# A change to a kernel

A Trainium2 kernel in Tile for eight cores. Each change is traced through the code before it is run; then its result is given, and at the end why.

## The inputs

From the reference program:

~~~python
kernel_name = 'mk_seq_preln_d1_jaxref_r4_fa48b6'
_drawn_inputs = setup_float32
def setup_float32(seed: int=0):
    np.random.seed(seed)
    _w = jnp.asarray
    def _L0_attn_setup():
        import jax, jax.numpy as jnp
        import numpy as np
        H = 16
        W = 128
        NEG = -1000000000.0
        key = jax.random.key(0)
        k1, k2 = jax.random.split(key)
        x = jax.random.normal(k1, (4, 1024, 256), dtype=jnp.float32)
        w_qkv = jax.random.normal(k2, (256, 768), dtype=jnp.float32) * 0.02
        return {'x': x, 'w_qkv': w_qkv}
    _L0_attn_in = _L0_attn_setup()
    def _L0_ffn_setup():
        import jax, jax.numpy as jnp
        import numpy as np
        ALPHA = 1.702
        LIMIT = 7.0
        K = 2
        key = jax.random.key(0)
        ks = jax.random.split(key, 4)
        B, S, H, E, I = (1, 256, 256, 8, 256)
        return {'hidden_states': jax.random.normal(ks[0], (B, S, H), jnp.float32), 'router_weight': jax.random.normal(ks[1], (E, H), jnp.float32), 'router_bias': jnp.zeros((E,), jnp.float32), 'gate_up_proj': jax.random.normal(ks[2], (E, H, 2 * I), jnp.float32) * 0.02, 'gate_up_bias': jnp.zeros((E, 2 * I), jnp.float32), 'down_proj': jax.random.normal(ks[3], (E, I, H), jnp.float32) * 0.02, 'down_bias': jnp.zeros((E, H), jnp.float32)}
    _L0_ffn_in = _L0_ffn_setup()
    _d = {'L0_attn_x': _L0_attn_in['x'], 'L0_attn_w_qkv': _L0_attn_in['w_qkv'], 'L0_ffn_router_weight': _L0_ffn_in['router_weight'], 'L0_ffn_router_bias': _L0_ffn_in['router_bias'], 'L0_ffn_gate_up_proj': _L0_ffn_in['gate_up_proj'], 'L0_ffn_gate_up_bias': _L0_ffn_in['gate_up_bias'], 'L0_ffn_down_proj': _L0_ffn_in['down_proj'], 'L0_ffn_down_bias': _L0_ffn_in['down_bias']}
    _x0 = _d['L0_attn_x']
    _d['L0_attn_x'] = jax.random.normal(jax.random.fold_in(jax.random.key(0), 1), (32, 512, 256), dtype=_x0.dtype)
    del _x0
    return _d
def setup_float32(seed=0):
    import zlib
    import numpy as np
    out = dict(_drawn_inputs(seed))
    spreads = {'L0_ffn_router_bias': (0.0, 2.0),
     'L0_ffn_gate_up_bias': (0.0, 0.439),
     'L0_ffn_down_bias': (0.0, 0.1)}
    factors = {'L0_attn_w_qkv': 2.871}
    for name, (base, spread) in spreads.items():
        noise = np.random.default_rng([zlib.crc32(name.encode()), seed]).standard_normal(out[name].shape)
        drawn = base * np.exp(spread * noise) if base else spread * noise
        out[name] = jnp.asarray(drawn.astype(out[name].dtype))
    for name, factor in factors.items():
        out[name] = (out[name] * factor).astype(out[name].dtype)
    return out
def setup_inputs():
    return {k: jnp.asarray(v).astype(jnp.bfloat16) for k, v in setup_float32(0).items()}
~~~

## The kernel

This version passes the check below. Parts that the changes do not touch are left out, as marked.

~~~python
import math
import ml_dtypes
import numpy as np
from concourse import bass, mybir
from concourse.libnrt import PhysicalAddress
from concourse.replica_groups import get_dma_mask_from_physical, logical_to_physical_core_id
BF = mybir.dt.bfloat16
FP16 = mybir.dt.float16
F32 = mybir.dt.float32
I32 = mybir.dt.int32
U32 = mybir.dt.uint32
U16 = mybir.dt.uint16
ACT = mybir.ActivationFunctionType
OP = mybir.AluOpType
AX = mybir.AxisListType
POOL = mybir.EngineType.Pool
NSEQ = 4
L = 512
NT = L // 128
D = 256
H = 16
NE = 8
BLOCKS = [[0, 1], [2, 3]]
NB = len(BLOCKS)
TS = 128
GT = 6
MAXB = max(len(b) for b in BLOCKS)
EPS = 1e-5
ALPHA = 1.702
LIMIT = 7.0
GLU_LIMIT = ALPHA * LIMIT / (1 + math.exp(-ALPHA * LIMIT))
SAFE = (1e-30, 1e20)
def input_shard_spec():
    return {}
def _consts():
# ... lines 36 to 42 left out
    groups = {
        "b": (np.float32, {
# ... lines 45 to 48 left out
            "iota": np.tile(p, (128, 1)),
            "iota8": np.tile(np.arange(8), (128, 1)),
        }),
        "h": (np.float32, {"spread": spread.reshape(128, 1024)}),
        "f": (np.float32, {
            "par": np.stack([(p // 16) % 2 == 0, (p // 16) % 2 == 1], 1),
            "iota8f": np.tile(np.arange(8), (128, 1)),
            "tstart": np.tile(np.arange(2 * MAXB * NT + NE - 1) * TS, (128, 1)),
# ... lines 57 to 68 left out
def _phys(logical):
    return PhysicalAddress.from_phys(logical_to_physical_core_id(logical))
def plain(tc, ins, out):
    nc = tc.nc
    V, PE, A = nc.vector, nc.tensor, nc.scalar
# ... lines 74 to 76 left out
        tc.psum_pool(name="fp", bufs=2) as fp,
    ):
        def const(v, name):
            src = nc.inline_tensor(np.ascontiguousarray(v).astype(ml_dtypes.bfloat16))
            t = fw.tile(list(v.shape), BF, name=name)
            nc.sync.dma_start(out=t[:], in_=src[:, :])
            return t
        ident, ones = const(np.eye(128), "f_ident"), const(np.ones((1, 128)), "f_ones")
        iota8 = const(np.tile(np.arange(8.0), (128, 1)), "f_iota8")
        wqkv = fw.tile([128, 2, 768], BF, name="f_wqkv")
        nc.sync.dma_start(out=wqkv[:], in_=ins["L0_attn_w_qkv"][:, :].rearrange("(k p) f -> p k f", p=128))
        gu = fw.tile([128, 2, NE, 512], BF, name="f_gu")
        dn = fw.tile([128, 2, NE, D], BF, name="f_dn")
# ... lines 90 to 93 left out
        gub, dnb = fw.tile([1, NE, 512], BF, name="f_gub"), fw.tile([1, NE, D], BF, name="f_dnb")
        nc.sync.dma_start(out=gub[:], in_=ins["L0_ffn_gate_up_bias"][:, :].rearrange("(o e) f -> o e f", o=1))
        nc.sync.dma_start(out=dnb[:], in_=ins["L0_ffn_down_bias"][:, :].rearrange("(o e) f -> o e f", o=1))
        rb, rw = fw.tile([1, NE], BF, name="f_rb"), fw.tile([128, D], BF, name="f_rw")
# ... lines 98 to 100 left out
        rwT = fw.tile([128, 2, NE], BF, name="f_rwT")
        pt = fp.tile([128, 2, 128], BF, name="f_pr", tag="t")
        for k in range(2):
            PE.transpose(pt[:, k], rw[:, k * 128 : (k + 1) * 128], ident[:])
        V.tensor_copy(out=rwT[:], in_=pt[:, :, 0:NE])
        def normed_T(src, name):
            st, mv = fs.tile([128, NT, 6], F32, name="f_st"), fs.tile([128, NT, 2], F32, name="f_mv")
            xh = fs.tile([128, NT, D], BF, name="f_xh")
            res = fs.tile([128, 2, L], BF, name=name)
            sd = fs.tile([128, NT, 1], F32, name="f_sd")
            for t in range(NT):
                V.bn_stats(out=st[:, t], in_=src[:, t])
                V.bn_aggr(out=mv[:, t], in_=st[:, t])
            V.tensor_scalar(out=sd[:], in0=mv[:, :, 1:2], scalar1=EPS, scalar2=None, op0=OP.add)
            A.activation(out=sd[:], in_=sd[:], func=ACT.Sqrt)
            V.reciprocal(out=sd[:], in_=sd[:])
            for t in range(NT):
                V.tensor_scalar(
                    out=xh[:, t], in0=src[:, t], scalar1=mv[:, t, 0:1], scalar2=sd[:, t], op0=OP.subtract, op1=OP.mult
                )
                pt = fp.tile([128, 2, 128], BF, name="f_pt", tag="t")
                for k in range(2):
                    PE.transpose(pt[:, k], xh[:, t, k * 128 : (k + 1) * 128], ident[:])
                V.tensor_copy(out=res[:, :, t * 128 : (t + 1) * 128], in_=pt[:])
            return res
        with tc.For_i(0, nseq, 1) as i:
            x = fs.tile([128, NT, D], BF, name="f_x")
            nc.sync.dma_start(out=x[:], in_=x_in[bass.ds(i, 1)].rearrange("o (t p) d -> p (o t) d", p=128))
            xT = normed_T(x, "f_xT")
            v = fs.tile([128, NT, D], BF, name="f_v")
            for t in range(NT):
                pv = fp.tile([128, D], F32, name="f_pv", tag="a")
                for k in range(2):
                    PE.matmul(pv[:], xT[:, k, t * 128 : (t + 1) * 128], wqkv[:, k, 512:768], start=k == 0, stop=k == 1)
                V.tensor_copy(out=v[:, t], in_=pv[:])
            x1 = fs.tile([128, NT, D], F32, name="f_x1")
            V.tensor_copy(out=x1[:], in_=x[:])
            for h in range(H):
                qk = fs.tile([16, 2, L], BF, name="f_qk")
                for o in range(2):
                    pq = fp.tile([16, L], F32, name="f_pq", tag="a")
                    for k in range(2):
                        c = o * 256 + h * 16
                        PE.matmul(pq[:], wqkv[:, k, c : c + 16], xT[:, k], start=k == 0, stop=k == 1)
                    V.tensor_copy(out=qk[:, o], in_=pq[:])
                for n in range(NT):
                    k0, k1 = max(n - 1, 0), min(n + 2, NT)
                    w = (k1 - k0) * 128
                    sc = fp.tile([128, 384], F32, name="f_sc", tag="s")
                    PE.matmul(sc[:, 0:w], qk[:, 0, n * 128 : (n + 1) * 128], qk[:, 1, k0 * 128 : k1 * 128], start=True, stop=True)
                    mx = fs.tile([128, 1], F32, name="f_mx")
                    V.reduce_max(out=mx[:], in_=sc[:, 0:w], axis=AX.X)
                    V.tensor_scalar(out=mx[:], in0=mx[:], scalar1=-0.25, scalar2=None, op0=OP.mult)
                    pe = fs.tile([128, 384], BF, name="f_pe")
                    A.activation(out=pe[:, 0:w], in_=sc[:, 0:w], func=ACT.Exp, bias=mx[:], scale=0.25)
                    sm = fs.tile([128, 1], F32, name="f_sm")
                    V.reduce_sum(out=sm[:], in_=pe[:, 0:w], axis=AX.X)
                    V.reciprocal(out=sm[:], in_=sm[:])
                    pt = fp.tile([128, 3, 128], BF, name="f_pp", tag="t")
                    pT = fs.tile([128, 3, 128], BF, name="f_pT")
                    for j in range(k1 - k0):
                        PE.transpose(pt[:, j], pe[:, j * 128 : (j + 1) * 128], ident[:])
                    V.tensor_copy(out=pT[:, 0 : k1 - k0], in_=pt[:, 0 : k1 - k0])
                    pa = fp.tile([128, 16], F32, name="f_pa", tag="a")
                    for j in range(k1 - k0):
                        PE.matmul(pa[:], pT[:, j], v[:, k0 + j, h * 16 : (h + 1) * 16], start=j == 0, stop=j == k1 - k0 - 1)
                    o = x1[:, n, h * 16 : (h + 1) * 16]
                    V.scalar_tensor_tensor(out=o, in0=pa[:], scalar=sm[:], in1=o, op0=OP.mult, op1=OP.add)
            x2T = normed_T(x1, "f_x2T")
            pw = fs.tile([128, NT, NE], F32, name="f_pw")
            for t in range(NT):
                tok = slice(t * 128, (t + 1) * 128)
                pl = fp.tile([128, NE], F32, name="f_pl", tag="a")
                for k in range(2):
                    PE.matmul(pl[:], x2T[:, k, tok], rwT[:, k], start=k == 0, stop=False)
                PE.matmul(pl[:], ones[:], rb[:], start=False, stop=True)
                lg, top = fs.tile([128, NE], F32, name="f_lg"), fs.tile([128, 8], F32, name="f_top")
                idx, idf = fs.tile([128, 8], U32, name="f_idx"), fs.tile([128, 8], F32, name="f_idf")
# ... lines 179 to 182 left out
                nm, ev = fs.tile([128, 1], F32, name="f_nm"), fs.tile([128, 8], F32, name="f_ev")
                V.tensor_scalar(out=nm[:], in0=top[:, 0:1], scalar1=-1.0, scalar2=None, op0=OP.mult)
                A.activation(out=ev[:], in_=top[:], func=ACT.Exp, bias=nm[:])
                V.reduce_sum(out=nm[:], in_=ev[:], axis=AX.X)
                V.reciprocal(out=nm[:], in_=nm[:])
                V.tensor_scalar(out=ev[:], in0=ev[:], scalar1=nm[:], scalar2=None, op0=OP.mult)
                w2 = fs.tile([128, NE], F32, name="f_w2")
# ... lines 190 to 194 left out
            for t in range(NT):
                tok = slice(t * 128, (t + 1) * 128)
                for e in range(NE):
                    pg = fp.tile([128, 512], F32, name="f_pg", tag="s")
                    for k in range(2):
                        PE.matmul(pg[:], x2T[:, k, tok], gu[:, k, e], start=k == 0, stop=False)
                    PE.matmul(pg[:], ones[:], gub[:, e], start=False, stop=True)
                    gate, sg, up = (fs.tile([128, D], F32, name=f"f_{q}") for q in ("gate", "sg", "up"))
                    ac = fs.tile([128, D], BF, name="f_ac")
                    V.tensor_scalar(out=gate[:], in0=pg[:, 0:256], scalar1=LIMIT, scalar2=None, op0=OP.min)
                    A.activation(out=sg[:], in_=gate[:], func=ACT.Sigmoid, scale=ALPHA)
                    V.tensor_tensor(out=gate[:], in0=gate[:], in1=sg[:], op=OP.mult)
                    V.tensor_scalar(out=up[:], in0=pg[:, 256:512], scalar1=-LIMIT, scalar2=LIMIT, op0=OP.max, op1=OP.min)
                    V.scalar_tensor_tensor(out=ac[:], in0=up[:], scalar=1.0, in1=gate[:], op0=OP.add, op1=OP.mult)
                    pt = fp.tile([128, 2, 128], BF, name="f_pc", tag="t")
                    acT = fs.tile([128, 2, 128], BF, name="f_acT")
                    for k in range(2):
                        PE.transpose(pt[:, k], ac[:, k * 128 : (k + 1) * 128], ident[:])
                    V.tensor_copy(out=acT[:], in_=pt[:])
                    py = fp.tile([128, D], F32, name="f_py", tag="a")
                    for k in range(2):
                        PE.matmul(py[:], acT[:, k], dn[:, k, e], start=k == 0, stop=False)
                    PE.matmul(py[:], ones[:], dnb[:, e], start=False, stop=True)
                    V.scalar_tensor_tensor(out=x1[:, t], in0=py[:], scalar=pw[:, t, e : e + 1], in1=x1[:, t], op0=OP.mult, op1=OP.add)
            ob = fs.tile([128, NT, D], BF, name="f_ob")
            V.tensor_copy(out=ob[:], in_=x1[:])
            nc.sync.dma_start(out=out[bass.ds(i, 1)].rearrange("o (t p) d -> p (o t) d", p=128), in_=ob[:])
def kernel(tc, ins, outs):
# ... lines 223 to 228 left out
    out = outs[0]
    es = ExitStack()
    with es:
        P = lambda name, bufs=1: es.enter_context(tc.sbuf_pool(name=name, bufs=bufs))
        cpool = P("consts")
        pers = P("pers")
        seqp = P("seq", 2)
        small = P("small", 4)
        moe = P("moe", 3)
        xgp = P("xgp", 4)
        ygp = P("ygp", 2)
        blk = P("blk", 1)
        ps_m = es.enter_context(tc.psum_pool(name="ps_m", bufs=3))
        ps_av = es.enter_context(tc.psum_pool(name="ps_av", bufs=1))
        es_exp, es_sc = ExitStack(), ExitStack()
        expp = es_exp.enter_context(tc.sbuf_pool(name="exp", bufs=14))
        ps_sc = es_sc.enter_context(tc.psum_pool(name="ps_sc", bufs=2))
        pid = nc.sync.partition_id()
        xs = [pers.tile([128, NT, D], BF, name=f"x{s}") for s in range(NSEQ)]
        def load_x(s):
            nc.sync.dma_start(
                out=xs[s][:],
                in_=x_in[bass.ds(pid * NSEQ + s, 1)].rearrange("o (t p) d -> p (o t) d", p=128),
            )
        load_x(0)
        cst = {}
        tables = _consts()
        def load_consts(g, dt, np_dt):
            off, table = tables[g]
            src = nc.inline_tensor(table.astype(np_dt))
            t = cpool.tile([128, table.shape[1]], dt, name=f"c_{g}")
            nc.scalar.dma_start(out=t[:], in_=src[:, :])
            for k, (o, n) in off.items():
                cst[k] = t[:, o : o + n]
        load_consts("b", BF, ml_dtypes.bfloat16)
        load_consts("f", F32, np.float32)
        wqkv = cpool.tile([128, 2, 768], BF, name="wqkv")
        nc.scalar.dma_start(out=wqkv[:], in_=w_in[:, :].rearrange("(k p) f -> p k f", p=128))
        ident, upper, ones, rowb = (cst[k] for k in ("ident", "upper", "ones", "rowb"))
        par = cst["par"]
        kz = [pers.tile([128, 2, 4, L], BF, name=f"kz{i}") for i in range(2)]
        for f in range(2):
            nc.vector.memset(kz[0][:, f], 0.0)
            nc.gpsimd.memset(kz[1][:, f], 0.0)
        mhalf = cpool.tile([128, NT, 1], F32, name="mhalf")
        nc.gpsimd.memset(mhalf[:], -0.5)
        for s in range(1, NSEQ):
            load_x(s)
        vaug = [pers.tile([128, H, 17], BF, name=f"vaug{i}") for i in range(NSEQ * NT)]
        wall = cpool.tile([128, NE, 1536], BF, name="wall")
        wgu = wall[:, :, 0:1024].rearrange("p e (k f) -> p e k f", k=2)
        wdn = wall[:, :, 1024:1536].rearrange("p e (k f) -> p e k f", k=2)
        dnb = cpool.tile([128, NE, D], BF, name="dnb")
        rwT = cpool.tile([128, 2, NE], BF, name="rwT")
        def load_router():
            rw = cpool.tile([128, D], BF, name="rw")
            nc.gpsimd.memset(rw[:], 0.0)
            nc.sync.dma_start(out=rw[0:NE], in_=rw_in[:, :])
            rlast = cpool.tile([128, 1], F32, name="rlast")
# ... lines 288 to 291 left out
            pt = ps_m.tile([128, 2, 128], BF, name="pt_rw", tag="m")
# ... lines 293 to 295 left out
        def load_experts():
# ... lines 297 to 301 left out
            gub = cpool.tile([NE, 512], BF, name="gub")
            nc.sync.dma_start(out=gub[:], in_=gub_in[:, :])
            nc.gpsimd.tensor_scalar(out=gub[:, 256:512], in0=gub[:, 256:512], scalar1=1.0, scalar2=None, op0=OP.add)
            for h in range(2):
                wlast = ygp.tile([128, 4, 512], BF, name="wlast", tag="yg")
# ... lines 307 to 321 left out
        x2T = [pers.tile([128, len(q) * L, 2], BF, name=f"x2T{b}") for b, q in enumerate(BLOCKS)]
        recs = pers.tile([128, NSEQ * NT, H], F32, name="recs")
        top = [
            [blk.tile([128, len(q) * NT, 8], dt, name=f"top{b}{n}") for n, dt in (("v", F32), ("i", U32))]
# ... lines 326 to 328 left out
        stage = [nc.dram_tensor(f"stage{s}", [128, 7, NT, D], BF)[:, :, :, :] for s in range(3)]
        stage += [pers.tile([128, 7, NT, D], BF, name=f"stage{s}") for s in range(3, NSEQ)]
        flag = pers.tile([128, 1], F32, name="flag")
        flags = pers.tile([128, 7, 1], F32, name="flags")
        NROW = NSEQ * NT * H
        nc.gpsimd.memset(flags[:], float(NROW))
        V = nc.vector
        last = {}
        def behind(inst, other):
            tc.add_manual_dep(
                inst, other.name,
                mybir.DependencyInfo(mybir.DependencyClass.NoSync, mybir.DependencyReason.DATA), reason="order",
            )
        def ordered(one):
            if "dve" in last:
                behind(one.ins, last["dve"])
            return one
        def layernorm(src, dst, by, split):
            st = small.tile([128, NT, 6], F32, name="st")
            mv = small.tile([128, NT, 2], F32, name="mv")
            rs = small.tile([128, NT, 1], F32, name="rs")
            ve = small.tile([128, NT, 1], F32, name="ve")
            for t in range(NT):
                ordered(V.bn_stats(out=st[:, t], in_=src[:, t]))
                V.bn_aggr(out=mv[:, t], in_=st[:, t])
            for ts in [slice(0, NT - 1), slice(NT - 1, NT)] if split else [slice(0, NT)]:
                V.tensor_scalar(out=ve[:, ts], in0=mv[:, ts, 1:2], scalar1=EPS, scalar2=None, op0=OP.add)
                last["pow"] = nc.gpsimd.tensor_tensor(out=rs[:, ts], in0=ve[:, ts], in1=mhalf[:, ts], op=OP.pow).ins
            yield 2
            for t in range(NT):
                one = by.tensor_scalar(
                    out=dst[:, t], in0=src[:, t], scalar1=mv[:, t, 0:1], scalar2=rs[:, t], op0=OP.subtract, op1=OP.mult
                )
                if by is V:
                    ordered(one)
            last.setdefault("dve", one.ins)
        pre = {}
        def pre_attn(s):
            xh = seqp.tile([128, NT, D], BF, name="xh")
            yield from layernorm(xs[s], xh, nc.gpsimd if s == 1 else V, False)
            yield 2
            pt = ps_m.tile([128, 2, L], BF, name="pt", tag="m")
            for k in range(2):
                for t in range(NT):
                    nc.tensor.transpose(pt[:, k, t * 128 : (t + 1) * 128], xh[:, t, k * 128 : (k + 1) * 128], ident)
                if k == 0:
                    yield 1
            xT = seqp.tile([128, 2, L], BF, name="xT")
            nc.vector.tensor_copy(out=xT[:], in_=pt[:])
            yield 2
            kT = seqp.tile([128, 2, L], BF, name="kT")
            qe = seqp.tile([128, 2, 2, L], BF, name="qe")
            pre[s] = (kz[s % 2], qe)
            for f in range(2):
                pk = ps_m.tile([128, L], F32, name="pk", tag="m")
                for k in range(2):
                    nc.tensor.matmul(pk[:], wqkv[:, k, 256 + f * 128 : 256 + (f + 1) * 128], xT[:, k], start=k == 0, stop=k == 1)
                nc.vector.tensor_copy(out=kT[:, f], in_=pk[:])
                for j in range(4):
                    rows = slice(32 * j, 32 * j + 32)
                    if s == 0:
                        nc.vector.tensor_copy(out=kz[0][rows, f, j], in_=kT[rows, f])
                    else:
                        nc.sync.dma_start(out=kz[s % 2][rows, f, j], in_=kT[rows, f])
                yield 1
                pq = ps_m.tile([128, L], F32, name="pq", tag="m")
                for k in range(2):
                    nc.tensor.matmul(pq[:], wqkv[:, k, f * 128 : (f + 1) * 128], xT[:, k], start=k == 0, stop=k == 1)
                for r in range(2):
                    if s == 0:
                        nc.scalar.activation(out=qe[:, f, r], in_=pq[:], func=ACT.Copy, scale=par[:, r : r + 1])
                    else:
                        nc.vector.tensor_scalar(
                            out=qe[:, f, r], in0=pq[:], scalar1=par[:, r : r + 1], scalar2=None, op0=OP.mult
                        )
                yield 1
            for t in range(NT):
                nc.gpsimd.memset(vaug[s * NT + t][:, :, 16:17], 1.0)
                pv = ps_m.tile([128, D], F32, name="pv", tag="m")
                for k in range(2):
                    nc.tensor.matmul(pv[:], xT[:, k, t * 128 : (t + 1) * 128], wqkv[:, k, 512:768], start=k == 0, stop=k == 1)
                nc.vector.tensor_copy(
                    out=vaug[s * NT + t][:, :, 0:16], in_=pv[:].rearrange("p (h e) -> p h e", h=H)
                )
                yield 1
        def q_range(kb):
            return max(kb - 1, 0), min(kb + 2, NT)
        ex, pa, todo = {}, {}, []
        def av(s, n, f, r):
            if (f, r) == (0, 0):
                pa[n] = ps_av.tile([128, H, 17], F32, name="pa")
            kbs = [kb for kb in range(NT) if abs(kb - n) <= 1]
            for j in range(4):
                h = f * 8 + 2 * j + r
                for i, kb in enumerate(kbs):
                    c = (n - q_range(kb)[0]) * 128
                    nc.tensor.matmul(
                        pa[n][:, h, :], ex[s, kb, f, r][:, j, c : c + 128], vaug[s * NT + kb][:, h, :],
                        start=i == 0, stop=i == len(kbs) - 1,
                    )
            if (f, r) == (1, 1):
                g = s * NT + n
                nc.vector.reciprocal(out=recs[:, g, :], in_=pa[n][:, :, 16])
                at = small.tile([128, H, 16], BF, name="at")
                nc.vector.tensor_tensor(
                    out=at[:], in0=pa[n][:, :, 0:16], in1=recs[:, g, :].unsqueeze(2).to_broadcast([128, H, 16]), op=OP.mult
                )
                last["dve"] = nc.vector.tensor_tensor(
                    out=x1[s][:, n], in0=xs[s][:, n], in1=at[:].rearrange("p h e -> p (h e)"), op=OP.add
                ).ins
        def av_next():
            if todo:
                av(*todo.pop(0))
        def attn(s):
            kz, qe = pre.pop(s)
            for kb in range(NT):
                a, b = q_range(kb)
                n = (b - a) * 128
                g = 4 if n == 256 else 2
                for f in range(2):
                    for r in range(2):
                        et = expp.tile([128, 4, 384], BF, name="et")
                        ex[s, kb, f, r] = et
                        for j0 in range(0, 4, g):
                            sc = ps_sc.tile([128, g, 1024 // g], F32, name="sc")
                            for j in range(j0, j0 + g):
                                nc.tensor.matmul(
                                    sc[:, j - j0, 0:n], kz[:, f, j, kb * 128 : (kb + 1) * 128],
                                    qe[:, f, r, a * 128 : b * 128], start=True, stop=True,
                                )
                            nc.scalar.activation(
                                out=et[:, j0 : j0 + g, 0:n], in_=sc[:, :, 0:n], func=ACT.Exp, scale=0.25
                            )
                            if j0 == 0:
                                av_next()
                        todo.extend((s, m, f, r) for m in ([kb - 1] if kb else []))
                        yield
            todo.extend((s, NT - 1, f, r) for f in range(2) for r in range(2))
        def post(s):
            b, sb = next((b, q.index(s)) for b, q in enumerate(BLOCKS) if s in q)
            xh = seqp.tile([128, NT, D], BF, name="xh")
            yield from layernorm(x1[s], xh, V, True)
            nc.gpsimd.memset(xh[:, :, 255:256], 1.0)
            yield 3 if s < NSEQ - 1 else 2
            pt = ps_m.tile([128, 2, L], BF, name="pt", tag="m")
            for k in range(2):
                for t in range(NT):
                    nc.tensor.transpose(pt[:, k, t * 128 : (t + 1) * 128], xh[:, t, k * 128 : (k + 1) * 128], ident)
                if k == 0:
                    yield 1
            to, src = x2T[b][:, sb * L : (sb + 1) * L, :], pt[:].rearrange("p k t -> p t k")
            if s == NSEQ - 1:
                nc.scalar.activation(out=to, in_=src, func=ACT.Copy)
            else:
                V.tensor_copy(out=to, in_=src)
            yield 2
            pl = ps_m.tile([128, NT, NE], F32, name="pl", tag="m")
            for t in range(NT):
                for k in range(2):
                    o = sb * L + t * 128
                    nc.tensor.matmul(pl[:, t, :], x2T[b][:, o : o + 128, k], rwT[:, k, :], start=k == 0, stop=k == 1)
            lg = small.tile([128, NT, NE], F32, name="lg")
            nc.vector.tensor_copy(out=lg[:], in_=pl[:])
            for t in range(NT):
                g = sb * NT + t
                V.max(out=top[b][0][:, g], in_=lg[:, t])
                V.max_index(out=top[b][1][:, g], in_max=top[b][0][:, g], in_values=lg[:, t])
            if s == BLOCKS[b][-1]:
                yield from route(b)
        def sizes(b):
            ntb = len(BLOCKS[b]) * NT
            ntiles = 2 * ntb * 128 // TS + NE - 1
            return ntb, ntiles, -(-ntiles // GT) * GT
        def route(b):
            NTB, NTILES, NTILES_G = sizes(b)
            TB = NTB * 128
            vals, idx = top[b]
            ev = blk.tile([128, NTB, 8], F32, name=f"ev{b}")
            V.tensor_tensor(out=ev[:], in0=vals[:], in1=vals[:, :, 0:1].to_broadcast([128, NTB, 8]), op=OP.subtract)
            nc.scalar.activation(out=ev[:], in_=ev[:], func=ACT.Tanh, scale=0.5)
            den = blk.tile([128, NTB, 8], F32, name=f"den{b}")
            V.tensor_scalar(out=den[:], in0=ev[:], scalar1=-1.0, scalar2=1.0, op0=OP.mult, op1=OP.add)
            V.reciprocal(out=den[:], in_=den[:])
            V.scalar_tensor_tensor(out=ev[:], in0=ev[:], scalar=1.0, in1=den[:], op0=OP.add, op1=OP.mult)
            sm = blk.tile([128, NTB], F32, name=f"sm{b}")
            V.reduce_sum(out=sm[:], in_=ev[:], axis=AX.X)
            V.reciprocal(out=sm[:], in_=sm[:])
            pw = blk.tile([128, 2, NTB], F32, name=f"pw{b}")
            V.scalar_tensor_tensor(
                out=pw[:].rearrange("p k t -> p t k"), in0=ev[:, :, 0:2], scalar=1 / ALPHA,
                in1=sm[:].unsqueeze(2).to_broadcast([128, NTB, 2]), op0=OP.mult, op1=OP.mult,
            )
            m12 = blk.tile([128, 2, NTB, NE], F32, name=f"m12{b}")
# ... lines 522 to 526 left out
            mm = blk.tile([128, NTB, NE], BF, name=f"mm{b}")
            V.tensor_tensor(out=mm[:], in0=m12[:, 0], in1=m12[:, 1], op=OP.add)
            yield 3
            pr = ps_m.tile([128, NTB + 1, NE], F32, name="pr", tag="m")
# ... lines 531 to 536 left out
            ci = blk.tile([128, NE], I32, name=f"ci{b}")
# ... lines 538 to 540 left out
            cf = blk.tile([128, NE], F32, name=f"cf{b}")
            V.tensor_copy(out=cf[:], in_=ci[:])
            end = blk.tile([128, NE], F32, name=f"end{b}")
            zero8 = blk.tile([128, NE], F32, name=f"zero8{b}")
            nc.gpsimd.memset(zero8[:], 0.0)
            V.tensor_tensor_scan(out=end[:], data0=cf[:], data1=zero8[:], initial=0.0, op0=OP.add, op1=OP.add)
            beg = blk.tile([128, NE], F32, name=f"beg{b}")
            V.tensor_tensor(out=beg[:], in0=end[:], in1=cf[:], op=OP.subtract)
            rk = blk.tile([128, NTB, NE], F32, name=f"rk{b}")
            V.tensor_tensor(out=rk[:], in0=pr[:, 0:NTB, :], in1=beg[:].unsqueeze(1).to_broadcast([128, NTB, NE]), op=OP.add)
            sl = blk.tile([128, 2, NTB, NE], F32, name=f"sl{b}")
            for k in range(2):
                V.tensor_tensor(out=sl[:, k], in0=m12[:, k], in1=rk[:], op=OP.mult)
            slot = blk.tile([128, 2 * NTB], F32, name=f"slot{b}")
            V.reduce_sum(out=slot[:], in_=sl[:].rearrange("p k t e -> p (k t) e"), axis=AX.X)
            cmp = blk.tile([1, NTILES, NE], F32, name=f"cmp{b}")
# ... lines 557 to 560 left out
            te = blk.tile([1, NTILES], F32, name=f"te{b}")
            V.reduce_sum(out=te[:], in_=cmp[:], axis=AX.X)
            tei = blk.tile([1, NTILES], I32, name=f"tei{b}")
            V.tensor_scalar(out=tei[:], in0=te[:], scalar1=float(NE - 1), scalar2=None, op0=OP.min)
            sloti = blk.tile([128, 2 * NTB], I32, name=f"sloti{b}")
            V.tensor_copy(out=sloti[:], in_=slot[:])
            rt = blk.tile([128, 2, 2 * NTB], I32, name=f"rt{b}")
            V.tensor_scalar(out=rt[:, 0], in0=sloti[:], scalar1=TS - 1, scalar2=None, op0=OP.bitwise_and)
            V.tensor_scalar(out=rt[:, 1], in0=sloti[:], scalar1=sh, scalar2=None, op0=OP.arith_shift_right)
            rtf = blk.tile([128, 2, 2 * NTB], BF, name=f"rtf{b}")
            V.tensor_copy(out=rtf[:], in_=rt[:])
            ohr = blk.tile([128, 2 * NTB, TS], FP16, name="ohr")
# ... lines 573 to 577 left out
            oht = blk.tile([128, 2 * NTB, NTILES_G], FP16, name="oht")
# ... lines 579 to 582 left out
            rhs = blk.tile([128, 2 * NTB, 2, NTILES_G], FP16, name="rhs")
# ... lines 584 to 593 left out
            pi = ps_m.tile([128, 2, NTILES_G], F32, name="pi", tag="m")
            for q in range(2 * NTB):
                nc.tensor.matmul(pi[:], ohr[:, q], rhs[:, q], start=q == 0, stop=q == 2 * NTB - 1)
            tv = blk.tile([128, 2, NTILES_G], F32, name=f"tv{b}")
            V.tensor_copy(out=tv[:], in_=pi[:])
            v, pslot = tv[:, 0], tv[:, 1]
            ta = blk.tile([128, NTILES_G], F32, name=f"ta{b}")
            V.scalar_tensor_tensor(out=ta[:], in0=v, scalar=-1.0, in1=v, op0=OP.mult, op1=OP.max)
            tok = blk.tile([128, NTILES_G], F32, name=f"tok{b}")
            V.tensor_scalar(out=tok[:], in0=ta[:], scalar1=-1.0, scalar2=0.0, op0=OP.add, op1=OP.max)
            tokh = blk.tile([128, NTILES_G], FP16, name=f"tokh{b}")
            V.tensor_scalar(out=tokh[:], in0=tok[:], scalar1=float(TB - 1), scalar2=None, op0=OP.min)
            yield 2
            pgi = ps_m.tile([128, 8, NTILES_G], F32, name="pgi", tag="m")
            for c in range(8):
                nc.tensor.matmul(pgi[:, c], cst["spread"][:, c * 128 : (c + 1) * 128], tokh[:], start=True, stop=True)
            gi = blk.tile([128, NTILES_G * TS // 16], U16, name=f"gi{b}")
            V.tensor_copy(out=gi[:].rearrange("p (t c) -> p c t", c=8), in_=pgi[:])
            second = blk.tile([128, NTILES_G], F32, name=f"second{b}")
            V.tensor_scalar(out=second[:], in0=v, scalar1=0.0, scalar2=float(TB), op0=OP.is_lt, op1=OP.mult)
            none = blk.tile([128, NTILES_G], F32, name=f"none{b}")
            V.tensor_scalar(out=none[:], in0=v, scalar1=0.0, scalar2=float(4 * TB), op0=OP.is_equal, op1=OP.mult)
            V.scalar_tensor_tensor(out=ta[:], in0=ta[:], scalar=-1.0, in1=second[:], op0=OP.add, op1=OP.add)
            dest = blk.tile([128, NTILES_G], I32, name=f"dest{b}")
# ... lines 618 to 622 left out
        def gather(b, g):
            gi = routed[b][3]
            xg[b, g] = xgp.tile([128, GT * TS], U32, name="xg")
            nc.gpsimd.indirect_copy(
                out=xg[b, g][:], data=x2T[b][:].rearrange("p t k -> p (t k)").bitcast(U32),
                idxs=gi[:, g * GT * TS // 16 : (g + 1) * GT * TS // 16], i_know_this_is_slow=True,
            )
        def experts(b):
            NTB, NTILES, NTILES_G = sizes(b)
            TB = NTB * 128
            tei, dest, pslot, _ = routed[b]
            ydram[b] = nc.dram_tensor(f"y_rows{b}", [2 * TB, D], BF)
# ... lines 635 to 637 left out
            def gate_up(j):
                g, gj = divmod(j, GT)
                if (gj == 0 and (b, g) not in xg) or (gj == 1 and (g + 1) * GT < NTILES):
                    gather(b, g if gj == 0 else g + 1)
                xv = xg[b, g][:].bitcast(BF).rearrange("p (t k) -> p t k", k=2)
                e = nc.values_load(
                    tei[0:1, j : j + 1], engines={mybir.EngineType.PE}, min_val=0, max_val=NE - 1,
                    skip_runtime_bounds_check_because="a count of experts, clamped to NE - 1",
                )
                pg = psum["pg"].tile([128, 512], F32, name="pg")
                for k in range(2):
                    nc.tensor.matmul(
                        pg[:], xv[:, gj * TS : (gj + 1) * TS, k], wflat[:, bass.ds(e * 1536 + k * 512, 512)],
                        start=k == 0, stop=k == 1,
                    )
                gate, up = pg[:, 0:256], pg[:, 256:512]
                th = moe.tile([128, D], BF, name="th", bufs=5)
                nc.scalar.activation(out=th[:], in_=gate, func=ACT.Silu, scale=ALPHA)
                uc = moe.tile([128, D], BF, name="uc", bufs=5)
                V.tensor_scalar(out=uc[:], in0=up, scalar1=1.0 - LIMIT, scalar2=1.0 + LIMIT, op0=OP.max, op1=OP.min)
                ac = moe.tile([128, 2, 128], BF, name="ac", bufs=5)
                last["ac"] = last["dve"] = V.scalar_tensor_tensor(
                    out=ac[:].rearrange("p c t -> p (c t)"), in0=th[:], scalar=GLU_LIMIT, in1=uc[:], op0=OP.min, op1=OP.mult
                ).ins
                return e, ac
            def transpose(e, ac):
                pt = ps_m.tile([128, 2, 128], BF, name="pt_ac", tag="m")
                for k in range(2):
                    nc.tensor.transpose(pt[:, k], ac[:, k], ident)
                act = moe.tile([128, 2, 128], BF, name="act")
                nc.scalar.activation(out=act[:], in_=pt[:], func=ACT.Copy)
                return e, act
            def down(j, e, act):
                py = ps_m.tile([128, D], F32, name="py", tag="m")
                nc.tensor.matmul(py[:], rowb, bflat[:, bass.ds(e * 256, 256)], start=True, stop=False)
                for k in range(2):
                    nc.tensor.matmul(
                        py[:], act[:, k], wflat[:, bass.ds(e * 1536 + (1024 + k * 256), 256)], start=False, stop=k == 1
                    )
                y = late[0].tile([128, D], BF, name="y")
                nc.scalar.activation(out=y[:], in_=py[:], func=ACT.Copy, scale=pslot[:, j : j + 1])
                sc = nc.gpsimd.indirect_dma_start(
                    out=yd[:, :], out_offset=bass.IndirectOffsetOnAxis(ap=dest[:].bitcast(U32)[:, j : j + 1], axis=0),
                    in_=y[:], in_offset=None, bounds_check=2 * TB - 1, oob_is_err=False,
                )
                for one in scat:
                    tc.declare_no_dep(sc.ins, one, reason="rows are distinct")
                scat.append(sc.ins)
            gu, tr = {}, {}
            for j in range(NTILES + 3):
# ... lines 688 to 691 left out
                if 0 <= j - 3:
                    down(j - 3, *tr.pop(j - 3))
                yield
        def combine(b):
            src = ydram[b][:, :].rearrange("(k t p) d -> p k t d", k=2, p=128)
            for sb, s in enumerate(BLOCKS[b]):
                yg = ygp.tile([128, 2, NT, D], BF, name="yg", tag="yg")
                for k in range(2):
                    ld = (nc.scalar if b == NB - 1 else nc.sync).dma_start(out=yg[:, k], in_=src[:, k, sb * NT : (sb + 1) * NT])
                    for one in scatters[b]:
                        tc.add_manual_dep(
# ... lines 703 to 708 left out
        with tc.collective(replica_groups=[list(range(8))], shared_outs=[t[:] for t in stage] + [flags[:]], sems=NSEQ + 1) as cc:
            def check_rows():
                cl = blk.tile([128, NSEQ * NT, H], F32, name="cl")
                first = V.tensor_scalar(out=cl[:], in0=recs[:], scalar1=SAFE[0], scalar2=SAFE[1], op0=OP.max, op1=OP.min)
                behind(first.ins, last["ac"])
                V.tensor_tensor(out=cl[:], in0=cl[:], in1=recs[:], op=OP.is_equal)
                V.reduce_sum(out=flag[:], in_=cl[:].rearrange("p g h -> p (g h)"), axis=AX.X)
            def unsafe_rows():
                low = small.tile([128, 1], F32, name="low")
                red = V.tensor_reduce(out=low[:], in_=flags[:, :, 0], axis=AX.X, op=OP.min)
                behind(red.ins, last["ac"])
                V.tensor_tensor(out=low[:], in0=low[:], in1=flag[:], op=OP.min)
                bad = small.tile([128, 1], BF, name="bad")
                V.tensor_scalar(out=bad[:], in0=low[:], scalar1=NROW - 0.5, scalar2=None, op0=OP.is_lt)
                pb = ps_m.tile([1, 1], F32, name="pb", tag="m")
                nc.tensor.matmul(pb[:], bad[:], ones[:, 0:1], start=True, stop=True)
                badi = blk.tile([1, 1], I32, name="badi")
                V.tensor_copy(out=badi[:], in_=pb[:])
                return nc.values_load(badi[0:1, 0:1], min_val=0, max_val=128)
# ... lines 728 to 745 left out
            def collect(b):
                for arm in tc.SwitchCoreId([POOL], n=128):
                    r = arm.logical % 8
                    base = arm.logical - r
                    if r == 0:
# ... lines 751 to 755 left out
                        if b == 0:
                            cc.wait_inc(cc.sems[NSEQ], n, acquire=[flags[:]])
                for s in BLOCKS[b]:
                    for q in (1, 2, 3, 4, 5, 6, 7, 0):
                        nc.sync.dma_start(
                            out=out[NSEQ * q + s].rearrange("(t p) d -> p t d", p=128),
                            in_=stage[s][:, q - 1] if q else obuf[s][:], cond=(pid == 0), cond_hint=True,
                        )
            def run(gen):
                for _ in gen:
                    pass
            step, waiting = [0], []
            def later(gen, start, urgent=False):
                waiting.append([step[0] + start, gen, urgent])
            def tick():
                for one in [w for w in waiting if w[0] <= step[0]]:
                    with tc.high_priority() if one[2] else ExitStack():
                        delay = next(one[1], None)
                    if delay is None:
                        waiting.remove(one)
                    else:
                        one[0] = step[0] + delay
                step[0] += 1
            in_order = lambda: tc.manual_schedule(engines={mybir.EngineType.PE})
            psum = {}
            with in_order():
                first = pre_attn(0)
                with tc.high_priority():
                    for _ in range(6):
                        next(first)
                for s in range(NSEQ):
                    if s + 1 < NSEQ:
                        later(pre_attn(s + 1), 0)
                    if s:
                        later(post(s - 1), 5)
                    for i, _ in enumerate(attn(s)):
# ... lines 792 to 796 left out
                            later(load_router(), 0)
                        if (s, i) == (1, 4):
                            load_experts()
                        tick()
                es_sc.close()
                psum["pg"] = es.enter_context(tc.psum_pool(name="ps_pg", bufs=4))
                e0 = experts(0)
                for _ in range(2):
                    next(e0)
                    av_next()
                    av_next()
                while todo:
                    av_next()
                es_exp.close()
                late.append(es.enter_context(tc.sbuf_pool(name="late", bufs=16)))
                later(post(NSEQ - 1), 0, True)
                tick()
                for _ in e0:
# ... lines 815 to 834 left out
~~~

## The check

Each version is built for the chip and then run in the instruction-level simulator with its race detector on. The run must end, and the outputs must be finite and agree with the reference within bounds. A version can fail by a data race, a semaphore race, a deadlock, NaN or inf, wrong values, a read of memory that it has not written, or a refusal by the build. The simulator fills memory that was never written with NaN and refuses most reads of bytes that still belong to an earlier tile. Tile gives a tile its slot at its first write; tiles of one tag take their slots in the order in which the code first writes them, while other ready work may be reordered; a deadlock over slots is found when the kernel is built.

## Change 1, to the kernel above

~~~diff
--- before.py
+++ after.py
@@ -141,7 +141,7 @@
                     pq = fp.tile([16, L], F32, name="f_pq", tag="a")
                     for k in range(2):
                         c = o * 256 + h * 16
-                        PE.matmul(pq[:], wqkv[:, k, c : c + 16], xT[:, k], start=k == 0, stop=k == 1)
+                        PE.matmul(pq[:, :], wqkv[:, k, c : c + 16], xT[:, k], start=k == 0, stop=k == 1)
                     V.tensor_copy(out=qk[:, o], in_=pq[:])
                 for n in range(NT):
                     k0, k1 = max(n - 1, 0), min(n + 2, NT)
@@ -238,11 +238,11 @@
         xgp = P("xgp", 4)
         ygp = P("ygp", 2)
         blk = P("blk", 1)
-        ps_m = es.enter_context(tc.psum_pool(name="ps_m", bufs=3))
+        ps_m = es.enter_context(tc.psum_pool(name="ps_m", bufs=1))
         ps_av = es.enter_context(tc.psum_pool(name="ps_av", bufs=1))
         es_exp, es_sc = ExitStack(), ExitStack()
         expp = es_exp.enter_context(tc.sbuf_pool(name="exp", bufs=14))
-        ps_sc = es_sc.enter_context(tc.psum_pool(name="ps_sc", bufs=2))
+        ps_sc = es_sc.enter_context(tc.psum_pool(name="ps_sc", bufs=3))
         pid = nc.sync.partition_id()
         xs = [pers.tile([128, NT, D], BF, name=f"x{s}") for s in range(NSEQ)]
         def load_x(s):
@@ -363,27 +363,27 @@
                     ordered(one)
             last.setdefault("dve", one.ins)
         pre = {}
+        def half(name, s):
+            return ps_m.tile([128, L], F32, name=name, tag="m") if s else ps_sc.tile([128, 2, L], F32, name=name, tag="sc")[:, 0]
         def pre_attn(s):
             xh = seqp.tile([128, NT, D], BF, name="xh")
             yield from layernorm(xs[s], xh, nc.gpsimd if s == 1 else V, False)
             yield 2
-            pt = ps_m.tile([128, 2, L], BF, name="pt", tag="m")
+            xT = seqp.tile([128, 2, L], BF, name="xT")
             for k in range(2):
+                pt = ps_m.tile([128, L], BF, name="pt", tag="m")
                 for t in range(NT):
-                    nc.tensor.transpose(pt[:, k, t * 128 : (t + 1) * 128], xh[:, t, k * 128 : (k + 1) * 128], ident)
-                if k == 0:
-                    yield 1
-            xT = seqp.tile([128, 2, L], BF, name="xT")
-            nc.vector.tensor_copy(out=xT[:], in_=pt[:])
-            yield 2
+                    nc.tensor.transpose(pt[:, t * 128 : (t + 1) * 128], xh[:, t, k * 128 : (k + 1) * 128], ident)
+                V.tensor_copy(out=xT[:, k], in_=pt[:])
+                yield 1 + k
             kT = seqp.tile([128, 2, L], BF, name="kT")
             qe = seqp.tile([128, 2, 2, L], BF, name="qe")
             pre[s] = (kz[s % 2], qe)
             for f in range(2):
-                pk = ps_m.tile([128, L], F32, name="pk", tag="m")
-                for k in range(2):
-                    nc.tensor.matmul(pk[:], wqkv[:, k, 256 + f * 128 : 256 + (f + 1) * 128], xT[:, k], start=k == 0, stop=k == 1)
-                nc.vector.tensor_copy(out=kT[:, f], in_=pk[:])
+                pk = half("pk", s)
+                for k in range(2):
+                    nc.tensor.matmul(pk[:, :], wqkv[:, k, 256 + f * 128 : 256 + (f + 1) * 128], xT[:, k], start=k == 0, stop=k == 1)
+                nc.vector.tensor_copy(out=kT[:, f], in_=pk[:, :])
                 for j in range(4):
                     rows = slice(32 * j, 32 * j + 32)
                     if s == 0:
@@ -391,15 +391,15 @@
                     else:
                         nc.sync.dma_start(out=kz[s % 2][rows, f, j], in_=kT[rows, f])
                 yield 1
-                pq = ps_m.tile([128, L], F32, name="pq", tag="m")
-                for k in range(2):
-                    nc.tensor.matmul(pq[:], wqkv[:, k, f * 128 : (f + 1) * 128], xT[:, k], start=k == 0, stop=k == 1)
+                pq = half("pq", s)
+                for k in range(2):
+                    nc.tensor.matmul(pq[:, :], wqkv[:, k, f * 128 : (f + 1) * 128], xT[:, k], start=k == 0, stop=k == 1)
                 for r in range(2):
                     if s == 0:
-                        nc.scalar.activation(out=qe[:, f, r], in_=pq[:], func=ACT.Copy, scale=par[:, r : r + 1])
+                        nc.scalar.activation(out=qe[:, f, r], in_=pq[:, :], func=ACT.Copy, scale=par[:, r : r + 1])
                     else:
                         nc.vector.tensor_scalar(
-                            out=qe[:, f, r], in0=pq[:], scalar1=par[:, r : r + 1], scalar2=None, op0=OP.mult
+                            out=qe[:, f, r], in0=pq[:, :], scalar1=par[:, r : r + 1], scalar2=None, op0=OP.mult
                         )
                 yield 1
             for t in range(NT):
@@ -450,7 +450,7 @@
                         et = expp.tile([128, 4, 384], BF, name="et")
                         ex[s, kb, f, r] = et
                         for j0 in range(0, 4, g):
-                            sc = ps_sc.tile([128, g, 1024 // g], F32, name="sc")
+                            sc = ps_sc.tile([128, g, 1024 // g], F32, name="sc", tag="sc")
                             for j in range(j0, j0 + g):
                                 nc.tensor.matmul(
                                     sc[:, j - j0, 0:n], kz[:, f, j, kb * 128 : (kb + 1) * 128],
@@ -470,18 +470,16 @@
             yield from layernorm(x1[s], xh, V, True)
             nc.gpsimd.memset(xh[:, :, 255:256], 1.0)
             yield 3 if s < NSEQ - 1 else 2
-            pt = ps_m.tile([128, 2, L], BF, name="pt", tag="m")
             for k in range(2):
+                pt = ps_m.tile([128, L], BF, name="pt", tag="m")
                 for t in range(NT):
-                    nc.tensor.transpose(pt[:, k, t * 128 : (t + 1) * 128], xh[:, t, k * 128 : (k + 1) * 128], ident)
-                if k == 0:
-                    yield 1
-            to, src = x2T[b][:, sb * L : (sb + 1) * L, :], pt[:].rearrange("p k t -> p t k")
-            if s == NSEQ - 1:
-                nc.scalar.activation(out=to, in_=src, func=ACT.Copy)
-            else:
-                V.tensor_copy(out=to, in_=src)
-            yield 2
+                    nc.tensor.transpose(pt[:, t * 128 : (t + 1) * 128], xh[:, t, k * 128 : (k + 1) * 128], ident)
+                to = x2T[b][:, sb * L : (sb + 1) * L, k]
+                if s == NSEQ - 1:
+                    nc.scalar.activation(out=to, in_=pt[:], func=ACT.Copy)
+                else:
+                    V.tensor_copy(out=to, in_=pt[:])
+                yield 1 + k
             pl = ps_m.tile([128, NT, NE], F32, name="pl", tag="m")
             for t in range(NT):
                 for k in range(2):
@@ -661,14 +659,14 @@
                 ).ins
                 return e, ac
             def transpose(e, ac):
-                pt = ps_m.tile([128, 2, 128], BF, name="pt_ac", tag="m")
+                pt = psum["t"].tile([128, 2, 128], BF, name="pt_ac", tag="t")
                 for k in range(2):
                     nc.tensor.transpose(pt[:, k], ac[:, k], ident)
                 act = moe.tile([128, 2, 128], BF, name="act")
                 nc.scalar.activation(out=act[:], in_=pt[:], func=ACT.Copy)
                 return e, act
             def down(j, e, act):
-                py = ps_m.tile([128, D], F32, name="py", tag="m")
+                py = psum["t"].tile([128, D], F32, name="py", tag="t")
                 nc.tensor.matmul(py[:], rowb, bflat[:, bass.ds(e * 256, 256)], start=True, stop=False)
                 for k in range(2):
                     nc.tensor.matmul(
@@ -800,6 +798,7 @@
                         tick()
                 es_sc.close()
                 psum["pg"] = es.enter_context(tc.psum_pool(name="ps_pg", bufs=4))
+                psum["t"] = es.enter_context(tc.psum_pool(name="ps_t", bufs=2))
                 e0 = experts(0)
                 for _ in range(2):
                     next(e0)
~~~

### Trace

**1. Hunks in order.**
- `plain`: `pq[:]` becomes `pq[:, :]`, on tag `a` of `fp`.
- Pools: `ps_m` bufs go 3 to 1 and `ps_sc` bufs 2 to 3.
- New `half(name, s)`: a `ps_m` tile of tag `m`, or for s == 0 the first half of a `ps_sc` tile of tag `sc`.
- `pre_attn`: `pt` becomes one [128, L] tile per k, each copied to `xT[:, k]`; `pk` and `pq` come from `half`.
- `attn`: an explicit `tag="sc"`.
- `post`: `pt` per k, copied to `x2T[b][:, ..., k]`.
- `transpose`/`down`: `pt_ac` and `py` move to `psum["t"]`, tag `t`.
- Driver: new pool `ps_t`, bufs=2, opened after `es_sc.close()`.

**2. `plain`.** `pq` is a [16, L] tile, so `pq[:, :]` names the same 16 by 512 region. Closed.

**3. PSUM space.** The Trainium skill's PSUM page gives 8 banks of 2 KiB per partition.
- `ps_m`: the printed tiles of tag `m` include `pk` 512*4 = 2048 B, `pt` 1024 B, `pv` 1024 B, `pr` 9*8*4 = 288 B. With NTILES = 2*8*128/128 + 7 = 23 and NTILES_G = 24, `pi` is 192 B and `pgi` 768 B. One bank.
- `ps_av`: 16*17*4 = 1088 B, one bank.
- `ps_sc`: `[128, 2, L]` and `[128, g, 1024 // g]` F32 are both 4096 B, two banks, times 3 = 6.

The first phase is 1 + 1 + 6 = 8. After `es_sc.close()`, `pg` takes 4 banks and `ps_t` 2 (`py` 1024 B and `pt_ac` 512 B, each padded to a bank), so 1 + 1 + 4 + 2 = 8. It fits exactly in both phases.

**4. Is `half` legal in both forms?** For s = 1..3 it returns a tile and `pk[:, :]` is the whole of it. For s = 0 it returns `tile[:, 0]`, an access pattern of [128, 512], which is sliced again by `[:, :]`; the code already slices such patterns, as in `cst["spread"][:, c * 128 : (c + 1) * 128]`. The output is 512 fp32 at the start of a two-bank slot, so one matmul stays in one bank. The second bank of that slot is never read through `pk`. The readers, `nc.vector.tensor_copy` and `nc.scalar.activation`, may both read PSUM. No operand is out of rule.

**5. Does tag `m` with one slot lock up?** A stall needs a tile of `m` whose last reader is coded after the first write of the next `m` tile, while that reader depends on later PE work. PE runs in code order under `in_order`.
- `pre_attn` k=0: four transposes, then `V.tensor_copy(out=xT[:, k], in_=pt[:])`, then `yield 1 + k`. The old version held `pt` across `yield 1`; this one does not. k=1 is the same, with `yield 2`.
- `pk`: two matmuls, then the copy to `kT`, all before `yield 1`. `pq`: two matmuls, then both `qe` writes, before `yield 1`.
- `pv`, t = 0..3: matmuls, copy, then yield.
- `post`: each `pt` is copied before its yield. `pl` is read by `lg` directly after its eight matmuls.
- `pi` is copied to `tv` and `pgi` to `gi` before anything else of the tag.
- `pb` is copied to `badi` at once.

For these, every reader precedes the next `m` write in code, so a code-order schedule always exists, and the earliest unissued instruction never waits on a later one for this slot.

**6. `pr` in `route`.** `pr` is read last by `rk`, after the left-out lines 531 to 536 and 538 to 540. Printed lines between `ci` and `rk` hold no yield and no other `m` tile. Even a yield after the matmuls would leave `rk` reachable by vector and GpSimd work alone, and only PE is under manual order. A yield inside the matmuls cannot be excluded from the printed lines; likewise `pt_rw` in `load_router` and the omitted part of `load_experts`. Left unguessed.

**7. Tag `sc` with `pk`/`pq` of sequence 0.** Six `next(first)` calls: layernorm's yield, `yield 2`, k=0, k=1, f=0 `pk`, f=0 `pq`. The yield count equals the old one, so `pre[0]` is set before `attn(0)` pops it. `pk` f=0 takes one slot, and `pq` and the next writers each take a free one of the three slots. The f=1 pair comes from the rest of `first`, whose driving lines are left out. Every `sc` tile is read by its Exp, and each `half` tile by its copies, before the next yield. The middle case, an Exp waiting for one of 14 `et` slots, depends on `av` work coded earlier, as `av_next()` placement is unchanged. No cycle arises.

**8. Contents of `xT` and `x2T`.** `xT[:, k]` is [128, 512], `pt` is [128, 512]; both halves are written before the `pk` matmuls read `xT[:, 0]` and `xT[:, 1]`. In `post`, `to` is `x2T[b][:, sb*L:(sb+1)*L, k]`, step 2, with 512 elements; element t, k receives transpose k at token t, the mapping of the old `"p k t -> p t k"`. With s = 3, sb = 1, the range is 512..1023, inside 1024. The stepped write is to SBUF, so the PSUM narrow-write rule does not apply. The transposes write contiguous bf16 runs of 128, even and word aligned, which is the form the PSUM page says lands at its own addresses.

**9. Could a transpose into the reused bank disturb accumulation?** The page says `first_mm` clears a bank's bits per quadrant. With one tile per slot, and each group of `pk`, `pl` or `pv` closed before the next tile enters the bank, no open group shares a bank with another tile. `pl` opens and closes four column groups one after another, each k=0 then k=1, and the groups do not interleave.

**10. `ps_t`.** It exists before `experts(0)` is first advanced. `pt_ac` is read by the `act` copy and `py` by the `y` copy at once, so two slots suffice. The new pool reuses `ps_sc` banks; Tile orders the new first writes behind the old accessors. `late[0]` is first needed at j = 3, after both early `next(e0)` calls.

**11. Weighing.** Space is exact and fits, contents match, and the printed `m` tiles are all drained before the next begins. The riskiest new access is the next `m` tile's first write into the single slot, closed for `pt` by `V.tensor_copy(out=xT[:, k], in_=pt[:])` ahead of its yield. What remains is the unseen handling of `pr` and `pt_rw`, where a build-time slot deadlock would be the failure. The forecast is a pass.

Verdict before the run: it passes the check (chance of passing: 82 in 100).

### Result

The version passed the check.

## Why change 1 passed

A near version deadlocked:

~~~text
concourse.bass_interp.DeadlockException: Deadlock detected!
Tile pv_951 (needed by I-952, InstMatmult from kernel.py::411) is waiting for a slot of tag 'm' of pool 'ps_m' (bufs=1); all of that tag's slots are held by pt_924.
If the tiles on a line above must be live at the same time, raise bufs= for their tag or give some of them another tag.
Core 0, ins I-953, InstMatmult from kernel.py::411 deadlocked waiting for instruction I-952, InstMatmult from kernel.py::411 to start in instruction I-953
Core 0, ins I-954, InstTensorCopy from kernel.py::412 deadlocked waiting for instruction I-953, InstMatmult from kernel.py::411 to complete in instruction I-954
[cut]
~~~

From that version to this one:

~~~diff
--- before.py
+++ after.py
@@ -370,13 +370,11 @@
             yield from layernorm(xs[s], xh, nc.gpsimd if s == 1 else V, False)
             yield 2
-            pt = ps_m.tile([128, 2, L], BF, name="pt", tag="m")
+            xT = seqp.tile([128, 2, L], BF, name="xT")
             for k in range(2):
+                pt = ps_m.tile([128, L], BF, name="pt", tag="m")
                 for t in range(NT):
-                    nc.tensor.transpose(pt[:, k, t * 128 : (t + 1) * 128], xh[:, t, k * 128 : (k + 1) * 128], ident)
-                if k == 0:
-                    yield 1
-            xT = seqp.tile([128, 2, L], BF, name="xT")
-            nc.vector.tensor_copy(out=xT[:], in_=pt[:])
-            yield 2
+                    nc.tensor.transpose(pt[:, t * 128 : (t + 1) * 128], xh[:, t, k * 128 : (k + 1) * 128], ident)
+                V.tensor_copy(out=xT[:, k], in_=pt[:])
+                yield 1 + k
             kT = seqp.tile([128, 2, L], BF, name="kT")
             qe = seqp.tile([128, 2, 2, L], BF, name="qe")
@@ -473,16 +471,14 @@
             nc.gpsimd.memset(xh[:, :, 255:256], 1.0)
             yield 3 if s < NSEQ - 1 else 2
-            pt = ps_m.tile([128, 2, L], BF, name="pt", tag="m")
             for k in range(2):
+                pt = ps_m.tile([128, L], BF, name="pt", tag="m")
                 for t in range(NT):
-                    nc.tensor.transpose(pt[:, k, t * 128 : (t + 1) * 128], xh[:, t, k * 128 : (k + 1) * 128], ident)
-                if k == 0:
-                    yield 1
-            to, src = x2T[b][:, sb * L : (sb + 1) * L, :], pt[:].rearrange("p k t -> p t k")
-            if s == NSEQ - 1:
-                nc.scalar.activation(out=to, in_=src, func=ACT.Copy)
-            else:
-                V.tensor_copy(out=to, in_=src)
-            yield 2
+                    nc.tensor.transpose(pt[:, t * 128 : (t + 1) * 128], xh[:, t, k * 128 : (k + 1) * 128], ident)
+                to = x2T[b][:, sb * L : (sb + 1) * L, k]
+                if s == NSEQ - 1:
+                    nc.scalar.activation(out=to, in_=pt[:], func=ACT.Copy)
+                else:
+                    V.tensor_copy(out=to, in_=pt[:])
+                yield 1 + k
             pl = ps_m.tile([128, NT, NE], F32, name="pl", tag="m")
             for t in range(NT):
~~~

The place most likely to break is tag `m`, now one slot under `ps_m` with `bufs=1`. PE runs in code order under `tc.manual_schedule`, and generators interleave at each `yield`. A tile that still needs PE work after a `yield` before its slot can be freed therefore deadlocks with any `m` tile that another generator writes there.

The near version shows this. Its `pt` was a `[128, 2, L]` tile that stayed open across `if k == 0: yield 1`: the k = 1 transposes and the copy out came after the yield. The message says `pv_951` waits for the only slot, held by `pt_924`. By its name `pt_924` is a `pt` of `pre_attn` or `post` (the message does not say which), and `pv` is a tile of `pre_attn`. Within one generator the copy out of `pt` is coded ahead of `pv`, so the two tiles belong to different generators. The slot is freed only after the remaining transposes, which stand behind the `pv` matmul on PE.

In the passing version each k has its own `pt`, and `V.tensor_copy(out=xT[:, k], in_=pt[:])`, or the copies to `to` in `post`, comes before `yield 1 + k`. No `pt` stays open across a yield. In the kernel before the change the same yield stood, and `bufs=3` protected it. The banks also fit: 1 + 1 + 6, then 1 + 1 + 4 + 2.

The trace in hindsight. The forecast was right. Step 5 decided it: it noted that the old code held `pt` across `yield 1`, which is the near version's fault, and that each new `pt` is copied before its yield. Recounts hold: 2048 B for `pk`, 4096 B for an `sc` tile, 23 tiles, 24 padded, 8 banks in each phase. Steps 6 and 7 rested on left-out lines: `pr`'s matmuls, `pt_rw`, and where `first` is driven on. The pass settles that no slot deadlock arises there in this build and that the first-write order of `sc` is workable; it does not settle anything about a chip.

To carry over. When a change cuts a tag shared by interleaved generators to one slot while PE keeps code order, check that every tile of that tag has its last reader coded before the generator's next `yield`.
